# A change to a kernel

A Trainium2 kernel in raw Bass. Each change is traced through the code before it is run; then its result is given, and at the end why.

## The inputs

From the reference program:

~~~python
kernel_name = 'mk_conv_seq_d1_conv_nchw512_b19259'
_drawn_inputs = setup_inputs
def setup_inputs(seed: int = 0):
    np.random.seed(seed)
    _w = jnp.asarray
    def _rec_inputs():
        import jax
        import jax.numpy as jnp
        _gk = jax.random.key(seed)
        x = 7.22e-05 + 1 * jax.random.normal(jax.random.fold_in(_gk, 1), (16, 512, 32, 32), jnp.float32)
        return x
    x = _rec_inputs()
    def _L0_conv_setup():
        import jax, jax.numpy as jnp
        import numpy as np
        C = 512
        NUM_HEADS = 8
        HEAD_DIM = C // NUM_HEADS
        GROUPS = 32
        EPS = 1e-05
        def _group_norm(x, w, b):
            N, Cc, H, W = x.shape
            xg = x.reshape(N, GROUPS, Cc // GROUPS, H, W)
            mean = xg.mean(axis=(2, 3, 4), keepdims=True)
            var = xg.var(axis=(2, 3, 4), keepdims=True)
            xg = (xg - mean) * jax.lax.rsqrt(var + EPS)
            return xg.reshape(N, Cc, H, W) * w[None, :, None, None] + b[None, :, None, None]
        key = jax.random.key(seed)
        ks = jax.random.split(key, 7)
        N, H, W = (16, 32, 32)
        x = jax.random.normal(ks[0], (N, C, H, W), dtype=jnp.float32)
        norm_w = jax.random.normal(ks[1], (C,), dtype=jnp.float32) * 0.02 + 1.0
        norm_b = jax.random.normal(ks[2], (C,), dtype=jnp.float32) * 0.02
        qkv_w = jax.random.normal(ks[3], (3 * C, C), dtype=jnp.float32) * (1.0 / np.sqrt(C))
        qkv_b = jax.random.normal(ks[4], (3 * C,), dtype=jnp.float32) * 0.02
        proj_w = jax.random.normal(ks[5], (C, C), dtype=jnp.float32) * (1.0 / np.sqrt(C))
        proj_b = jax.random.normal(ks[6], (C,), dtype=jnp.float32) * 0.02
        return {'x': x, 'norm_w': norm_w, 'norm_b': norm_b, 'qkv_w': qkv_w, 'qkv_b': qkv_b, 'proj_w': proj_w, 'proj_b': proj_b}
    _L0_conv_all = _L0_conv_setup()
    _L0_conv_in = {k: v for k, v in _L0_conv_all.items() if k in ('norm_w', 'norm_b', 'qkv_w', 'qkv_b', 'proj_w', 'proj_b', )}
    del _L0_conv_all
    return {
        "x": x,
        "L0_conv_norm_w": _L0_conv_in["norm_w"],
        "L0_conv_norm_b": _L0_conv_in["norm_b"],
        "L0_conv_qkv_w": _L0_conv_in["qkv_w"],
        "L0_conv_qkv_b": _L0_conv_in["qkv_b"],
        "L0_conv_proj_w": _L0_conv_in["proj_w"],
        "L0_conv_proj_b": _L0_conv_in["proj_b"],
    }
def setup_inputs(seed=0):
    import zlib
    import numpy as np
    out = dict(_drawn_inputs(seed))
    spreads = {}
    factors = {'L0_conv_norm_w': 8.0,
     'L0_conv_qkv_b': 2.894,
     'L0_conv_proj_b': 21.776,
     'L0_conv_norm_b': 2.891}
    for name, (base, spread) in spreads.items():
        noise = np.random.default_rng([zlib.crc32(name.encode()), seed]).standard_normal(out[name].shape)
        drawn = base * np.exp(spread * noise) if base else spread * noise
        out[name] = jnp.asarray(drawn.astype(out[name].dtype))
    for name, factor in factors.items():
        out[name] = (out[name] * factor).astype(out[name].dtype)
    return out
~~~

## The kernel

This version passes the check below. Parts that the changes do not touch are left out, as marked.

~~~python
from contextlib import ExitStack
import concourse.bass as bass
from concourse import mybir
N_IMG, C, S = 16, 512, 1024
HEADS, D = 8, 64
P128 = 128
KT = C // P128
PAIRS = HEADS // 2
ST = S // P128
TILES = 2 * ST
GRP = 8
GW = 256
HALF = 512
# ... lines 14 to 31 stand in the diff
def qkv_at(q, has_next):
    j = found(QKV_SLOTS, q)
    return None if j is None or (j >= 18 and not has_next) else (j // CHUNKS + 1, j % CHUNKS)
# ... lines 35 to 41 stand in the diff
        if (j := qkv_at(q, has_next)) is not None and j[1] % 2 == 0:
            out.append(("qkv", j[0], j[1] // 2))
        if (c := proj_at(q, has_prev)) is not None and c % 2 == 0:
# ... lines 45 to 51 left out
def build(nc, x, wqkvT, bqkv, wpT, bp, gnw, gnb, ident_in, avg_in, out):
# ... lines 53 to 58 left out
    with ExitStack() as ctx:
        def sb(name, shape, dt=fp32):
            return ctx.enter_context(nc.sbuf_tensor(name, shape, dt))
        def sem(name):
            return ctx.enter_context(nc.semaphore(name))
# ... lines 64 to 66 left out
        Q = sb("Q", [P128, 2, 2, S], f32r)
        K = sb("K", [P128, 2, 2, 2, S], f32r)
        V = sb("V", [P128, 2, ST, 2, 2 * D], f32r)
# ... lines 70 to 72 left out
        a_hi = sb("a_hi", [P128, KT, S], f32r)
        a_lo = sb("a_lo", [P128, KT, S], f32r)
        x_t = sb("x_t", [P128, 2, S])
# ... lines 76 to 81 stand in the diff
        avg = sb("avg", [P128, P128])
        b_qkv = sb("b_qkv", [P128, 3 * PAIRS])
        b_p = sb("b_p", [P128, KT])
# ... lines 85 to 88 left out
        rcp = sb("rcp", [P128, TILES])
        rT = sb("rT", [TILES, P128])
        bn6 = sb("bn6", [P128, KT, 2, 6])
        gsum = sb("gsum", [P128, KT])
        gdev4 = sb("gdev4", [P128, KT, 4])
        gmean = sb("gmean", [P128, KT])
        gdev = sb("gdev", [P128, KT])
# ... lines 96 to 101 stand in the diff
        ps_t = ctx.enter_context(nc.psum_tensor("ps_t", [P128, S], fp32))
        ps_o = ctx.enter_context(nc.psum_tensor("ps_o", [P128, HALF], fp32))
        ps_f = ctx.enter_context(nc.psum_tensor("ps_f", [P128, HALF], fp32))
        scores_done = sem("scores_done")
        ptrans_done = sem("ptrans_done")
        pv_done = sem("pv_done")
        qkv_done = sem("qkv_done")
        vtrans_done = sem("vtrans_done")
        proj_done = sem("proj_done")
        rtrans_done = sem("rtrans_done")
# ... lines 112 to 118 stand in the diff
        h_hi_done = sem("h_hi_done")
# ... lines 120 to 126 stand in the diff
        rcopy_done = sem("rcopy_done")
        stat_done = sem("stat_done")
        gn_read = sem("gn_read")
        gn_done = sem("gn_done")
        h32_done = sem("h32_done")
        res_done = sem("res_done")
        w_lo_done = sem("w_lo_done")
# ... lines 134 to 139 stand in the diff
        half_set = sem("half_set")
        const_in = sem("const_in")
        w_raw_in = [sem(f"w_raw_in{i}") for i in range(4)]
# ... lines 143 to 148 stand in the diff
        res_in = [sem(f"res_in{i}") for i in range(RES)]
        res_out = [sem(f"res_out{i}") for i in range(RES)]
        block = ctx.enter_context(nc.Block())
        def over_images(eng, body):
            body(0, False, True)
            with eng.Fori(1, LAST) as n:
                body(n, True, True)
            body(LAST, True, False)
# ... lines 157 to 163 stand in the diff
            else:
                eng.wait_ge(proj_done, (n - 1) * PROJ + 2 * (kind[1] + 1))
        @block.sync
        def _(sp):
            sp.dma_start(ident[:], ident_in).then_inc(const_in, 16)
            sp.dma_start(avg[:], avg_in).then_inc(const_in, 16)
            sp.dma_start(b_qkv[:], bqkv).then_inc(const_in, 16)
            sp.dma_start(b_p[:], bp).then_inc(const_in, 16)
            sp.dma_start(gn_w[:], gnw).then_inc(const_in, 16)
            sp.dma_start(gn_b[:], gnb).then_inc(const_in, 16)
            def load_x(m, use):
                k, s = use % KT, use % 2
                if use in (0, 1):
                    if not (isinstance(m, int) and m == 0):
                        sp.wait_ge(h_lo_done, KT * m - 1 + use)
                elif use < 6:
                    sp.wait_ge(stat_done, KT * m + use - 1)
                else:
                    sp.wait_ge(h_lo_done, KT * m + use - 5)
                sp.dma_start(x_t[:, s, :], x[m, k * P128:(k + 1) * P128, :]).then_inc(x_in[s], 16)
            def load_w_raw(b):
# ... lines 185 to 190 left out
                if b >= 4:
                    sp.wait_ge(w_lo_done, b - 3)
                dst = prob[:, (b % 4) // 2, (b % 2) * HALF:(b % 2 + 1) * HALF]
                sp.dma_start(dst.rearrange("p (k o) -> p k o", k=KT),
                             src.rearrange("(k p) o -> p k o", p=P128)).then_inc(w_raw_in[b % 4], 16)
            def store_w(b):
                sp.wait_ge(w_hi_done, b + 1)
                sp.wait_ge(w_lo_done, b + 1)
                sp.dma_start(w_scr[b], w_stage(b).bitcast(fp32)).then_inc(w_stored[b % WSTAGE], 16)
# ... lines 200 to 215 stand in the diff
                return c % RES, m * (PROJ // RES) + c // RES + 1
            def load_res(m, c):
                s, uses = res_use(m, c)
                if not (isinstance(m, int) and m == 0 and c < RES):
                    sp.wait_ge(res_out[s], (uses - 1) * 16)
                mt, half = c // 2, c % 2
                sp.dma_start(res[:, s, :], x[m, mt * P128:(mt + 1) * P128, half * HALF:(half + 1) * HALF]
                             ).then_inc(res_in[s], 16)
            def store_res(m, c):
                s, _ = res_use(m, c)
                mt, half = c // 2, c % 2
                sp.wait_ge(res_done, m * PROJ + c + 1)
# ... lines 228 to 240 left out
            load_x(0, 7)
            for s in range(WSTAGE):
                sp.wait_ge(w_stored[s], 16 * (3 * PAIRS + KT) // WSTAGE)
# ... lines 244 to 252 stand in the diff
            def body(n, has_prev, has_next):
                blocks = block_list(has_prev, has_next)
                following = ([("qkv", 1, 0), ("qkv", 1, 1)] if has_next else [("proj", 0), ("proj", 1)])
                blocks_from = blocks + following
                def load_after(local):
# ... lines 258 to 263 left out
                    else:
                        slot = (16 * N_IMG - 4 + nxt - len(blocks)) % WRING
                    load_w(w_block(blocks_from[nxt]), slot)
# ... lines 267 to 283 stand in the diff
                            load_x(n + 1, k)
                        if (k := found(X_SLOTS, q)) is not None:
                            load_x(n + 1, KT + k)
            over_images(sp, body)
# ... lines 288 to 297 stand in the diff
            for s in range(RES):
# ... lines 299 to 304 stand in the diff
                    pe.wait_ge(*fill_free[0])
                fill_free[0] = freed_by
            def three_passes(w, hi, lo, cols):
                steps = [(k, wh, mov) for k in range(KT) for wh, mov in ((0, hi), (0, lo), (1, hi))]
                for j, (k, wh, mov) in enumerate(steps):
                    last = nc.tensor.matmul(ps_f[:], w_ring[:, w, wh, k, :], mov[:, k, cols],
                                            start=(j == 0), stop=(j == len(steps) - 1))
                return last
            def qkv_chunk(P, c, ring, loads):
# ... lines 314 to 320 stand in the diff
                pe.wait_ge(h_lo_done, (m + 1) * KT)
            def proj_chunk(m, c, ring, loads):
                if c == 0:
                    pe.wait_ge(a_hi_done, (m + 1) * PAIRS)
                    pe.wait_ge(a_lo_done, (m + 1) * PAIRS)
                if c % 2 == 0:
                    pe.wait_ge(w_in[ring], loads * 16)
                half = c % 2
                take_fill_bank((res_done, m * PROJ + c + 1))
# ... lines 330 to 356 stand in the diff
                        last = nc.tensor.matmul(ps_s[:, i % 2, half * HALF:(half + 1) * HALF],
                                                Q[:, par, hd, t * P128:(t + 1) * P128],
                                                K[:, par, hd, hl, half * HALF:(half + 1) * HALF],
                                                start=(hl == 0), stop=(hl == 1))
                last.then_inc(scores_done, 1)
# ... lines 362 to 368 stand in the diff
                    for j, pt in enumerate((pt_hi, pt_lo)):
                        last = nc.tensor.matmul(ps_o[:, 0:GW], V[:, par, t, g // 4, :], pt[:, g % 2, t, :],
                                                start=(t == 0 and j == 0), stop=(t == ST - 1 and j == 1))
# ... lines 372 to 424 stand in the diff
        @block.scalar
        def _(act):
            def exp_tile(P, par, i):
                act.wait_ge(max_done, P * TILES + i + 1)
                if i == 0 and not (isinstance(P, int) and P < 2):
                    act.wait_ge(rcp_done, P - 1)
                nc.scalar.activation(prob[:, i % 2, :], ps_s[:, i % 2, :], ACT.Exp, bias=nmax[:, i % 2:i % 2 + 1],
                                     accum_out=rsum[:, par, i:i + 1]).then_inc(exp_done, 1)
            def pt_hi_tile(P, i):
                act.wait_ge(ptrans_done, P * TILES + i + 1)
                g = i // 2
                if i % 2 == 0 and (g >= 2 or not (isinstance(P, int) and P == 0)):
# ... lines 437 to 458 stand in the diff
                    nc.scalar.copy(o_tmp[0:D, :], ps_o[D:P128, 0:GW]).then_inc(o_copy_done, 1)
                else:
                    nc.scalar.copy(o_tmp[D:P128, :], ps_o[0:D, 0:GW]).then_inc(o_copy_done, 1)
            def a_hi_pair(P, p):
                act.wait_ge(mul_done, P + 1)
                if p == 0 and not (isinstance(P, int) and P == 0):
                    act.wait_ge(proj_done, P * 2)
                nc.scalar.copy(a_hi[:, p, :], U[:, p, :]).then_inc(a_hi_done, 1)
            def h_hi_tile(m, k):
                act.wait_ge(h32_done, m * KT + k + 1)
                if k == 0 and not (isinstance(m, int) and m == 0):
                    act.wait_ge(qkv_done, m * PAIRS * CHUNKS)
                nc.scalar.copy(h_hi[:, k, :], x_t[:, k % 2, :]).then_inc(h_hi_done, 1)
# ... lines 472 to 479 left out
                              SCALE if is_q else 1.0).then_inc(w_hi_done, 1)
            for k in range(KT):
# ... lines 482 to 489 stand in the diff
                    p, i = q // TILES, q % TILES
                    P = n * PAIRS + p
                    if i + 1 < TILES:
                        exp_tile(P, p % 2, i + 1)
# ... lines 494 to 514 stand in the diff
        def _(dve):
            def as32(ap):
                return ap.bitcast(fp32)
            def max_tile(P, i):
                dve.wait_ge(scores_done, P * TILES + i + 1)
                nc.vector.tensor_reduce(nmax[:, i % 2:i % 2 + 1], ps_s[:, i % 2, :], AX, ALU.max,
                                        negate=True).then_inc(max_done, 1)
            def pt_lo_tile(P, i):
                dve.wait_ge(pt_hi_done, P * TILES + i + 1)
                g = i // 2
# ... lines 525 to 548 stand in the diff
                if g == 0 and not (isinstance(P, int) and P < PAIRS):
                    dve.wait_ge(a_lo_done, P - PAIRS + 1)
                own = slice(0, D) if g // 4 == 0 else slice(D, P128)
                nc.vector.tensor_tensor(U[own, p, (g % 4) * GW:(g % 4 + 1) * GW], ps_o[own, 0:GW], o_tmp[own, :],
                                        ALU.add).then_inc(o_add_done, 1)
            def recip(P, par):
                dve.wait_ge(exp_done, (P + 1) * TILES)
                if not (isinstance(P, int) and P == 0):
                    dve.wait_ge(rtrans_done, P)
                nc.vector.reciprocal(rcp[:], rsum[:, par, :]).then_inc(rcp_done, 1)
            def r_copy(P):
# ... lines 560 to 566 stand in the diff
                ins.then_inc(dve_step, 1)
                dve.wait_ge(dve_step, m * per + steps[0])
            GN_LINKS = 3 + 7
            def stats_tile(m, k):
                dve.wait_ge(x_in[k % 2], 16 * (m * KT + k // 2 + 1))
                for half in range(2):
                    ins = nc.vector.bn_stats(bn6[:, k, half, :], x_t[:, k % 2, half * HALF:(half + 1) * HALF])
                ins.then_inc(stat_done, 1)
            parts = bn6[:].rearrange("p k h (e f) -> p (k h e) f", f=3)
            means = parts[:, :, 1].rearrange("p (k e) -> p k e", e=4)
            def channel_means(m):
                dve.wait_ge(stat_done, (m + 1) * KT)
                nc.vector.tensor_reduce(gsum[:], means, AX, ALU.add).then_inc(gn_done, 1)
# ... lines 580 to 586 stand in the diff
                flat = gdev4[:].rearrange("p k e -> p (k e)")
                link(nc.vector.tensor_tensor(flat, flat, flat, ALU.mult), m, GN_LINKS)
                link(nc.vector.scalar_tensor_tensor(out=flat, in0=parts[:, :, 2], scalar=4.0 / S, in1=flat,
                                                    op0=ALU.mult, op1=ALU.add), m, GN_LINKS)
# ... lines 591 to 597 stand in the diff
                link(nc.vector.tensor_tensor(gvar[:], gvar[:], grs[:], ALU.mult), m, GN_LINKS)
                link(nc.vector.tensor_scalar(gvar[:], gvar[:], -0.5, 1.5, ALU.mult, ALU.add), m, GN_LINKS)
# ... lines 600 to 603 left out
            def h32_tile(m, k):
                dve.wait_ge(x_in[k % 2], 16 * (m * KT + 2 + k // 2 + 1))
                nc.vector.tensor_scalar(x_t[:, k % 2, :], x_t[:, k % 2, :], gn_a[:, k:k + 1], gn_c[:, k:k + 1],
                                        ALU.mult, ALU.add).then_inc(h32_done, 1)
            def proj_out(m, c):
                dve.wait_ge(proj_done, m * PROJ + c + 1)
                dve.wait_ge(res_in[c % RES], 16 * (m * (PROJ // RES) + c // RES + 1))
                nc.vector.scalar_tensor_tensor(out=res[:, c % RES, :], in0=ps_f[:], scalar=b_p[:, c // 2:c // 2 + 1],
                                               in1=res[:, c % RES, :], op0=ALU.add, op1=ALU.add).then_inc(res_done, 1)
            dve.wait_ge(const_in, 96)
            for p in range(PAIRS):
                last = nc.vector.tensor_scalar(b_qkv[:, 3 * p:3 * p + 1], b_qkv[:, 3 * p:3 * p + 1], SCALE, None, ALU.mult)
            last.then_inc(bias_done, 1)
            def w_lo(b):
                dve.wait_ge(w_hi_done, b + 1)
                src = prob[:, (b % 4) // 2, (b % 2) * HALF:(b % 2 + 1) * HALF]
                hi, lo = w_stage(b)[:, 0:HALF], w_stage(b)[:, HALF:]
                is_q = b < 3 * PAIRS and b % 3 == 0
                nc.vector.scalar_tensor_tensor(out=lo, in0=src, scalar=SCALE if is_q else 1.0, in1=as32(hi),
                                               op0=ALU.mult, op1=ALU.subtract).then_inc(w_lo_done, 1)
            for b in range(3 * PAIRS + KT):
# ... lines 625 to 627 left out
                if b == 10:
                    channel_means(0)
                    deviations(0)
                    group_variance(0)
# ... lines 632 to 684 stand in the diff
        def _(pool):
            def h_lo_tile(m, k):
# ... lines 687 to 723 stand in the diff
def kernel(x, L0_conv_norm_w, L0_conv_norm_b, L0_conv_qkv_w, L0_conv_qkv_b, L0_conv_proj_w, L0_conv_proj_b):
    import numpy as np
# ... lines 726 to 747 left out
~~~

## The check

Each version is built for the chip and then run in the instruction-level simulator with its race detector on. The run must end, and the outputs must be finite and agree with the reference within bounds. A version can fail by a data race, a semaphore race, a deadlock, NaN or inf, wrong values, a read of memory that it has not written, or a refusal by the build. The simulator fills memory that was never written with NaN and refuses most reads of bytes that still belong to an earlier tile. The race detector takes semaphore waits and drains, with what follows from them, as order. Queue order serves between TensorE's matmuls and transposes, except in the row-tile case below; on another engine it does not order a compute instruction's write after an earlier compute instruction's read, whatever the distance. It also counts as data races, when nothing orders them, two engines on one PSUM bank and 32-partition quadrant, reads included; two matmuls from different row tiles of one tiling mode into one bank and quadrant; and two Pool instructions in which different Q7 cores both read or both write the same 16 partitions, the cores being counted from each operand's start partition. A wait on an engine's compute instruction covers its earlier compute instructions. Most reads of SBUF or PSUM bytes last written under another tensor's name are refused, padding included.

## Change 1, to the kernel above

~~~diff
--- before.py
+++ after.py
@@ -14,18 +14,20 @@
 EPS = 1e-5
 SCALE = D ** -0.5
 CHUNKS = 6
+COLUMN = (1, 2, 0)
+PIECES = 4
 PROJ = 2 * KT
-RES = 4
+RES = 2
 WRING = 2
 WSTAGE = 8
 LAST = N_IMG - 1
-QKV_SLOTS = [16 * p + i for p in range(3) for i in (1, 3, 5, 7, 9, 11)] + [48 + i for i in (5, 6, 8, 9, 11, 13)]
-VT_SLOTS = [14, 30, 46, 63]
+QKV_SLOTS = [16 * p + i for p in range(3) for i in (1, 3, 5, 7, 9, 11)] + [48 + i for i in (5, 6, 7, 8, 10, 12)]
+VT_SLOTS = [16 * p + i for p in range(4) for i in (8, 10, 12, 14)]
 PROJ_SLOTS = [13, 15, 29, 31, 45, 47, 49, 51]
-STAT_SLOTS = [16, 18, 20, 22]
-GN_MEAN_SLOT, GN_VAR_SLOT = 24, 26
+STAT_SLOTS = [7, 9, 11, 13]
+GN_MEAN_SLOT, GN_VAR_SLOT = 18, 20
 NORM_SLOTS = [44, 46, 49, 51]
-A_HI_SLOTS = [6, 53, 55, 57]
+A_HI_SLOTS = [8, 53, 55, 57]
 X_SLOTS = [33, 34, 47, 50]
 def found(slots, q):
     return slots.index(q) if q in slots else None
@@ -35,7 +37,8 @@
 def proj_at(q, has_prev):
     return found(PROJ_SLOTS, q) if has_prev else None
 def vt_at(q, has_next):
-    return q in VT_SLOTS and (q != VT_SLOTS[-1] or has_next)
+    j = found(VT_SLOTS, q)
+    return None if j is None or (j >= 12 and not has_next) else (j // PIECES + 1, j % PIECES)
 def block_list(has_prev, has_next):
     out = []
     for q in range(PAIRS * TILES):
@@ -76,6 +79,7 @@
         U = sb("U", [P128, PAIRS, S])
         R = sb("R", [P128, S])
         v32 = sb("v32", [P128, S])
+        kq32 = sb("kq32", [P128, 2, HALF])
         o_tmp = sb("o_tmp", [P128, GW])
         res = sb("res", [P128, RES, HALF])
         ident = sb("ident", [P128, P128])
@@ -96,6 +100,7 @@
         gvar = sb("gvar", [P128, KT])
         grs = sb("grs", [P128, KT])
         m_half = sb("m_half", [P128, KT])
+        one = sb("one", [P128, 1])
         gn_a = sb("gn_a", [P128, KT])
         gn_c = sb("gn_c", [P128, KT])
         ps_s = ctx.enter_context(nc.psum_tensor("ps_s", [P128, 2, S], fp32))
@@ -112,7 +117,7 @@
         gavg_done = sem("gavg_done")
         exp_done = sem("exp_done")
         pt_hi_done = sem("pt_hi_done")
-        qkv_hi_done = sem("qkv_hi_done")
+        qkv32_done = sem("qkv32_done")
         v_hi_done = sem("v_hi_done")
         o_copy_done = sem("o_copy_done")
         a_hi_done = sem("a_hi_done")
@@ -120,7 +125,6 @@
         w_hi_done = sem("w_hi_done")
         max_done = sem("max_done")
         pt_lo_done = sem("pt_lo_done")
-        qk_lo_done = sem("qk_lo_done")
         v_lo_done = sem("v_lo_done")
         o_add_done = sem("o_add_done")
         rcp_done = sem("rcp_done")
@@ -134,6 +138,8 @@
         bias_done = sem("bias_done")
         dve_step = sem("dve_step")
         root_done = sem("root_done")
+        kq_hi_done = sem("kq_hi_done")
+        split_done = sem("split_done")
         mul_done = sem("mul_done")
         a_lo_done = sem("a_lo_done")
         h_lo_done = sem("h_lo_done")
@@ -143,6 +149,7 @@
         w_stored = [sem(f"w_stored{i}") for i in range(WSTAGE)]
         w_in = [sem(f"w_in{i}") for i in range(WRING)]
         k_copied = sem("k_copied")
+        q_moved = [sem(f"q_moved{i}") for i in range(2)]
         x_in = [sem(f"x_in{i}") for i in range(2)]
         r_out = sem("r_out")
         r_in = sem("r_in")
@@ -157,7 +164,7 @@
         def w_stage(b):
             return (a_hi, a_lo)[b // 4 % 2][:, b % 4, :]
         def w_block(kind):
-            return 3 * (kind[1] % PAIRS) + kind[2] if kind[0] == "qkv" else 3 * PAIRS + kind[1]
+            return 3 * (kind[1] % PAIRS) + COLUMN[kind[2]] if kind[0] == "qkv" else 3 * PAIRS + kind[1]
         def block_freed(eng, n, kind):
             if kind[0] == "qkv":
                 eng.wait_ge(qkv_done, (n * PAIRS + kind[1]) * CHUNKS + 2 * (kind[2] + 1))
@@ -200,16 +207,19 @@
             def load_w(b, slot):
                 sp.dma_start(w_ring[:, slot].rearrange("p a k o -> p (a k o)").bitcast(fp32), w_scr[b]).then_inc(w_in[slot], 16)
             def copy_k(P, par, half):
-                sp.wait_ge(qk_lo_done, P * 4 + 3 + half)
+                sp.wait_ge(split_done, P * 4 + 1 + half)
                 cols = slice(half * HALF, (half + 1) * HALF)
                 sp.dma_start(K[D:P128, par, 0, :, cols].bitcast(fp32), K[0:D, par, 0, :, cols].bitcast(fp32)).then_inc(k_copied, 16)
                 sp.dma_start(K[0:D, par, 1, :, cols].bitcast(fp32), K[D:P128, par, 1, :, cols].bitcast(fp32)).then_inc(k_copied, 16)
+            def move_q(P, par, half):
+                sp.wait_ge(split_done, P * 4 + 3 + half)
+                cols = slice(half * HALF, (half + 1) * HALF)
+                sp.dma_start(Q[D:P128, par, 0, cols].bitcast(fp32), kq32[0:D, half, :]).then_inc(q_moved[half], 16)
+                sp.dma_start(Q[0:D, par, 1, cols].bitcast(fp32), kq32[D:P128, half, :]).then_inc(q_moved[half], 16)
             def spread_r(P, par):
                 sp.wait_ge(rcopy_done, P + 1)
                 sp.dma_start(r_scr[par].rearrange("h (t s) -> (h t) s", s=P128), rT[:]).then_inc(r_out, 16)
                 sp.wait_ge(r_out, (P + 1) * 16)
-                if not (isinstance(P, int) and P == 0):
-                    sp.wait_ge(mul_done, P)
                 sp.dma_start(R[0:D, :], r_scr[par, 0:1, :].broadcast_to((D, S))).then_inc(r_in, 16)
                 sp.dma_start(R[D:P128, :], r_scr[par, 1:2, :].broadcast_to((D, S))).then_inc(r_in, 16)
             def res_use(m, c):
@@ -244,9 +254,11 @@
             for b in range(3):
                 if b >= WRING:
                     block_freed(sp, 0, ("qkv", 0, b - WRING))
-                load_w(b, b % WRING)
-            copy_k(0, 0, 0)
-            copy_k(0, 0, 1)
+                load_w(COLUMN[b], b % WRING)
+            for half in range(2):
+                copy_k(0, 0, half)
+            for half in range(2):
+                move_q(0, 0, half)
             for t in range(WRING):
                 block_freed(sp, 0, ("qkv", 0, 3 - WRING + t))
                 load_w(w_block(("qkv", 1, t)), (3 + t) % WRING)
@@ -267,17 +279,20 @@
                 for q in range(PAIRS * TILES):
                     p, i = q // TILES, q % TILES
                     P = n * PAIRS + p
-                    if i == 1 and (p > 0 or has_prev):
+                    if i == 2 and (p > 0 or has_prev):
                         spread_r(P - 1, (p - 1) % 2)
                     if (j := qkv_at(q - 1, has_next)) is not None and j[1] % 2 == 1:
                         load_after(blocks.index(("qkv", j[0], j[1] // 2)))
                     if (c := proj_at(q - 1, has_prev)) is not None and c % 2 == 1:
                         load_after(blocks.index(("proj", c // 2)))
-                    if (j := qkv_at(q - 2, has_next)) is not None and j[1] in (2, 3):
-                        copy_k(n * PAIRS + j[0], j[0] % 2, j[1] - 2)
+                    if (j := qkv_at(q - 2, has_next)) is not None:
+                        if j[1] < 2:
+                            copy_k(n * PAIRS + j[0], j[0] % 2, j[1])
+                        elif j[1] >= 4:
+                            move_q(n * PAIRS + j[0], j[0] % 2, j[1] - 4)
                     if (c := proj_at(q - 2, has_prev)) is not None:
                         store_res(n - 1, c)
-                    if (c := proj_at(q + 3, has_prev)) is not None:
+                    if (c := proj_at(q + 1, has_prev)) is not None:
                         load_res(n - 1, c)
                     if has_next:
                         if (k := found(STAT_SLOTS, q + 1)) is not None:
@@ -288,10 +303,11 @@
             spread_r(PAIRS * N_IMG - 1, 1)
             for c in range(RES):
                 load_res(LAST, c)
-            for m in range(WRING, KT):
-                block_freed(sp, LAST + 1, ("proj", m - WRING))
-                load_w(3 * PAIRS + m, (16 * N_IMG - 4 + m) % WRING)
             for c in range(PROJ):
+                m = c // 2 + WRING
+                if c % 2 == 1 and m < KT:
+                    block_freed(sp, LAST + 1, ("proj", c // 2))
+                    load_w(3 * PAIRS + m, (16 * N_IMG - 4 + m) % WRING)
                 store_res(LAST, c)
                 if c + RES < PROJ:
                     load_res(LAST, c + RES)
@@ -299,6 +315,7 @@
                 sp.wait_ge(res_out[s], 16 * N_IMG * PROJ // RES)
         @block.tensor
         def _(pe):
+            o_free = [None]
             fill_free = [None]
             def take_fill_bank(freed_by):
                 if fill_free[0] is not None:
@@ -314,7 +331,7 @@
                 if c % 2 == 0:
                     pe.wait_ge(w_in[ring], loads * 16)
                 half = c % 2
-                take_fill_bank((qk_lo_done, P * 4 + c + 1) if c < 4 else (qkv_hi_done, P * CHUNKS + c + 1))
+                take_fill_bank((qkv32_done, P * CHUNKS + c + 1))
                 three_passes(ring, h_hi, h_lo, slice(half * HALF, (half + 1) * HALF)).then_inc(qkv_done, 1)
             def h_ready(m):
                 pe.wait_ge(h_hi_done, (m + 1) * KT)
@@ -330,27 +347,27 @@
                 three_passes(ring, a_hi, a_lo, slice(half * HALF, (half + 1) * HALF)).then_inc(proj_done, 1)
             def group_average(m, step):
                 pe.wait_ge(gn_done, 2 * m + 1 + step)
-                take_fill_bank((gn_read, 2 * m + 1 + step))
-                nc.tensor.matmul(ps_f[:, 0:KT], avg[:], gsum[:], start=True, stop=True).then_inc(gavg_done, 1)
-            def transpose_v(P, tiles_before):
-                pe.wait_ge(qkv_hi_done, (P + 1) * CHUNKS)
-                if tiles_before is not None:
-                    pe.wait_ge(pt_lo_done, tiles_before)
-                for t in range(ST):
-                    last = nc.tensor.transpose(ps_t[:, t * P128:(t + 1) * P128], v32[:, t * P128:(t + 1) * P128], ident[:])
+                o_free[0] = (gn_read, 2 * m + 1 + step)
+                nc.tensor.matmul(ps_o[:, GW:GW + KT], avg[:], gsum[:], start=True, stop=True).then_inc(gavg_done, 1)
+            def transpose_v(P, piece):
+                pe.wait_ge(qkv32_done, P * CHUNKS + 3 + piece // 2)
+                o_free[0] = (v_lo_done, P * PIECES + piece + 1)
+                for j in range(2):
+                    t = 2 * piece + j
+                    last = nc.tensor.transpose(ps_o[:, GW + j * P128:GW + (j + 1) * P128], v32[:, t * P128:(t + 1) * P128], ident[:])
                 last.then_inc(vtrans_done, 1)
-            def transpose_p(P, i, v_before):
-                if v_before is not None:
-                    pe.wait_ge(v_lo_done, v_before)
-                elif i > 0 or not (isinstance(P, int) and P == 0):
+            def transpose_p(P, i):
+                if i > 0 or not (isinstance(P, int) and P == 0):
                     pe.wait_ge(pt_lo_done, P * TILES + i)
                 for t in range(ST):
                     last = nc.tensor.transpose(ps_t[:, t * P128:(t + 1) * P128], prob[:, i % 2, t * P128:(t + 1) * P128], ident[:])
                 last.then_inc(ptrans_done, 1)
             def scores(P, par, i):
                 if i == 0:
-                    pe.wait_ge(qk_lo_done, (P + 1) * 4)
                     pe.wait_ge(k_copied, (P + 1) * 64)
+                    pe.wait_ge(q_moved[0], (P + 1) * 32)
+                if i == ST // 2:
+                    pe.wait_ge(q_moved[1], (P + 1) * 32)
                 hd, t = i // ST, i % ST
                 for half in range(2):
                     for hl in range(2):
@@ -362,7 +379,10 @@
             def pv_group(P, par, g):
                 pe.wait_ge(pt_lo_done, P * TILES + 2 * g + 2)
                 if g == 0:
-                    pe.wait_ge(v_lo_done, P + 1)
+                    pe.wait_ge(v_lo_done, (P + 1) * PIECES)
+                if o_free[0] is not None:
+                    pe.wait_ge(*o_free[0])
+                    o_free[0] = None
                 if g > 0 or not (isinstance(P, int) and P == 0):
                     pe.wait_ge(o_add_done, P * GRP + g)
                 for t in range(ST):
@@ -372,53 +392,54 @@
                 last.then_inc(pv_done, 1)
             def transpose_r(P):
                 pe.wait_ge(rcp_done, P + 1)
-                take_fill_bank((rcopy_done, P + 1))
-                nc.tensor.transpose(ps_f[0:TILES, 0:P128], rcp[:], ident[:]).then_inc(rtrans_done, 1)
+                o_free[0] = (rcopy_done, P + 1)
+                nc.tensor.transpose(ps_o[0:TILES, GW:GW + P128], rcp[:], ident[:]).then_inc(rtrans_done, 1)
             pe.wait_ge(const_in, 96)
             group_average(0, 0)
+            pe.wait_ge(gn_read, 1)
             group_average(0, 1)
+            pe.wait_ge(gn_read, 2)
             h_ready(0)
             for c in range(CHUNKS):
                 qkv_chunk(0, c, c // 2 % WRING, c // 2 // WRING + 1)
-            transpose_v(0, None)
+            for piece in range(PIECES):
+                if piece > 0:
+                    pe.wait_ge(v_lo_done, piece)
+                transpose_v(0, piece)
             scores(0, 0, 0)
             scores(0, 0, 1)
             def body(n, has_prev, has_next):
-                fill_free[0] = (qkv_hi_done, (n * PAIRS + 1) * CHUNKS)
+                fill_free[0] = (qkv32_done, (n * PAIRS + 1) * CHUNKS)
+                o_free[0] = (v_lo_done, (n * PAIRS + 1) * PIECES)
                 blocks = block_list(has_prev, has_next)
                 for q in range(PAIRS * TILES):
                     p, i = q // TILES, q % TILES
                     P = n * PAIRS + p
-                    v_before = None
-                    if q == 0:
-                        v_before = P + 1
-                    elif vt_at(q - 1, has_next):
-                        v_before = n * PAIRS + VT_SLOTS.index(q - 1) + 2
                     pe.wait_ge(exp_done, P * TILES + i + 1)
                     if i + 2 < TILES:
                         scores(P, p % 2, i + 2)
                     elif p < PAIRS - 1 or has_next:
                         scores(P + 1, (p + 1) % 2, i + 2 - TILES)
-                    transpose_p(P, i, v_before)
+                    transpose_p(P, i)
+                    if i == 0 and (p > 0 or has_prev):
+                        pv_group(P - 1, (p - 1) % 2, GRP - 1)
+                        transpose_r(P - 1)
+                    if i > 0 and i % 2 == 0:
+                        pv_group(P, p % 2, i // 2 - 1)
                     if has_next and q in (GN_MEAN_SLOT, GN_VAR_SLOT):
                         group_average(n + 1, (GN_MEAN_SLOT, GN_VAR_SLOT).index(q))
-                    if i == 0 and (p > 0 or has_prev):
-                        transpose_r(P - 1)
-                        pv_group(P - 1, (p - 1) % 2, GRP - 1)
-                    if i > 0 and i % 2 == 0:
-                        pv_group(P, p % 2, i // 2 - 1)
+                    if (j := vt_at(q, has_next)) is not None:
+                        transpose_v(n * PAIRS + j[0], j[1])
                     if (j := qkv_at(q, has_next)) is not None:
                         if j == (PAIRS, 0):
                             h_ready(n + 1)
                         qkv_chunk(n * PAIRS + j[0], j[1], *block_use(n, blocks.index(("qkv", j[0], j[1] // 2))))
                     if (c := proj_at(q, has_prev)) is not None:
                         proj_chunk(n - 1, c, *block_use(n, blocks.index(("proj", c // 2))))
-                    if vt_at(q, has_next):
-                        transpose_v(n * PAIRS + VT_SLOTS.index(q) + 1, P * TILES + i + 1)
             over_images(pe, body)
             last_pair = PAIRS * N_IMG - 1
+            pv_group(last_pair, (PAIRS - 1) % 2, GRP - 1)
             transpose_r(last_pair)
-            pv_group(last_pair, (PAIRS - 1) % 2, GRP - 1)
             for c in range(PROJ):
                 u = 16 * N_IMG - 4 + c // 2
                 proj_chunk(LAST, c, u % WRING, u // WRING + 1)
@@ -437,22 +458,21 @@
                     act.wait_ge(pv_done, P * GRP + g - 1)
                 nc.scalar.copy(pt_hi[:, g % 2, :, (i % 2) * P128:(i % 2 + 1) * P128],
                                ps_t[:].rearrange("p (t s) -> p t s", s=P128)).then_inc(pt_hi_done, 1)
-            def qkv_hi(P, par, p, c):
+            def qkv32(P, p, c):
                 t, half = c // 2, c % 2
                 cols = slice(half * HALF, (half + 1) * HALF)
+                b = 3 * p + COLUMN[t]
                 act.wait_ge(qkv_done, P * CHUNKS + c + 1)
-                b = 3 * p + t
+                if t == 0 and not (isinstance(P, int) and P == 0):
+                    act.wait_ge(q_moved[half], P * 32)
                 if t == 2:
-                    nc.scalar.activation(v32[:, cols], ps_f[:], ACT.Identity, bias=b_qkv[:, b:b + 1]).then_inc(qkv_hi_done, 1)
-                    return
-                A = Q[0:D, par, 0, cols] if t == 0 else K[0:D, par, 0, 0, cols]
-                B = Q[D:P128, par, 1, cols] if t == 0 else K[D:P128, par, 1, 0, cols]
-                nc.scalar.activation(A, ps_f[0:D, :], ACT.Identity, bias=b_qkv[0:D, b:b + 1])
-                nc.scalar.activation(B, ps_f[D:P128, :], ACT.Identity, bias=b_qkv[D:P128, b:b + 1]).then_inc(qkv_hi_done, 1)
-            def v_hi(P, par):
-                act.wait_ge(vtrans_done, P + 1)
-                dst = V[:, par].rearrange("p t h c -> p (t h) c")[:, :, 0:D]
-                nc.scalar.copy(dst, ps_t[:].rearrange("p (a c) -> p a c", c=D)).then_inc(v_hi_done, 1)
+                    act.wait_ge(split_done, P * 4 + 1 + half)
+                nc.scalar.activation(v32[:, cols] if t == 1 else kq32[:, half, :], ps_f[:], ACT.Identity,
+                                     bias=b_qkv[:, b:b + 1]).then_inc(qkv32_done, 1)
+            def v_hi(P, par, piece):
+                act.wait_ge(vtrans_done, P * PIECES + piece + 1)
+                dst = V[:, par, 2 * piece:2 * piece + 2].rearrange("p t h c -> p (t h) c")[:, :, 0:D]
+                nc.scalar.copy(dst, ps_o[:, GW:2 * GW].rearrange("p (a c) -> p a c", c=D)).then_inc(v_hi_done, 1)
             def o_copy(P, g):
                 act.wait_ge(pv_done, P * GRP + g + 1)
                 if g // 4 == 0:
@@ -482,8 +502,9 @@
                 h_hi_tile(0, k)
             act.wait_ge(bias_done, 1)
             for c in range(CHUNKS):
-                qkv_hi(0, 0, 0, c)
-            v_hi(0, 0)
+                qkv32(0, 0, c)
+            for piece in range(PIECES):
+                v_hi(0, 0, piece)
             exp_tile(0, 0, 0)
             def body(n, has_prev, has_next):
                 for q in range(PAIRS * TILES):
@@ -494,21 +515,26 @@
                     elif p < PAIRS - 1 or has_next:
                         exp_tile(P + 1, (p + 1) % 2, i + 1 - TILES)
                     pt_hi_tile(P, i)
-                    if vt_at(q, has_next):
-                        o = VT_SLOTS.index(q) + 1
-                        v_hi(n * PAIRS + o, o % 2)
+                    if (j := vt_at(q - 1, has_next)) is not None:
+                        act.wait_ge(vtrans_done, (n * PAIRS + j[0]) * PIECES + j[1] + 1)
+                    if has_next and q - 1 in (GN_MEAN_SLOT, GN_VAR_SLOT):
+                        act.wait_ge(gavg_done, 2 * (n + 1) + 1 + (GN_MEAN_SLOT, GN_VAR_SLOT).index(q - 1))
                     if i == 1 and (p > 0 or has_prev):
+                        act.wait_ge(rtrans_done, P)
                         o_copy(P - 1, GRP - 1)
                     if i >= 3 and i % 2 == 1:
                         o_copy(P, (i - 3) // 2)
+                    if (j := vt_at(q - 1, has_next)) is not None:
+                        v_hi(n * PAIRS + j[0], j[0] % 2, j[1])
                     if (j := qkv_at(q - 1, has_next)) is not None:
-                        qkv_hi(n * PAIRS + j[0], j[0] % 2, j[0] % PAIRS, j[1])
+                        qkv32(n * PAIRS + j[0], j[0] % PAIRS, j[1])
                     if (k := found(A_HI_SLOTS, q)) is not None and (k > 0 or has_prev):
                         a_hi_pair(n * PAIRS + k - 1, (k - 1) % PAIRS)
                     if has_next and (k := found(NORM_SLOTS, q - 1)) is not None:
                         h_hi_tile(n + 1, k)
             over_images(act, body)
             last_pair = PAIRS * N_IMG - 1
+            act.wait_ge(rtrans_done, last_pair + 1)
             o_copy(last_pair, GRP - 1)
             a_hi_pair(last_pair, PAIRS - 1)
         @block.vector
@@ -525,24 +551,10 @@
                 cols = slice((i % 2) * P128, (i % 2 + 1) * P128)
                 nc.vector.tensor_tensor(pt_lo[:, g % 2, :, cols], ps_t[:].rearrange("p (t s) -> p t s", s=P128),
                                         as32(pt_hi[:, g % 2, :, cols]), ALU.subtract).then_inc(pt_lo_done, 1)
-            def qk_lo(P, par, p, c):
-                t, half = c // 2, c % 2
-                cols = slice(half * HALF, (half + 1) * HALF)
-                b = 3 * p + t
-                dve.wait_ge(qkv_hi_done, P * CHUNKS + c + 1)
-                low, up = slice(0, D), slice(D, P128)
-                for hd, own, other in ((0, low, up), (1, up, low)):
-                    if t == 0:
-                        dst, hi = Q[other, par, hd, cols], Q[own, par, hd, cols]
-                    else:
-                        dst, hi = K[own, par, hd, 1, cols], K[own, par, hd, 0, cols]
-                    last = nc.vector.scalar_tensor_tensor(out=dst, in0=ps_f[own, :], scalar=b_qkv[own, b:b + 1],
-                                                          in1=as32(hi), op0=ALU.add, op1=ALU.subtract)
-                last.then_inc(qk_lo_done, 1)
-            def v_lo(P, par):
-                dve.wait_ge(v_hi_done, P + 1)
-                both = V[:, par].rearrange("p t h c -> p (t h) c")
-                nc.vector.tensor_tensor(both[:, :, D:2 * D], ps_t[:].rearrange("p (a c) -> p a c", c=D),
+            def v_lo(P, par, piece):
+                dve.wait_ge(v_hi_done, P * PIECES + piece + 1)
+                both = V[:, par, 2 * piece:2 * piece + 2].rearrange("p t h c -> p (t h) c")
+                nc.vector.tensor_tensor(both[:, :, D:2 * D], ps_o[:, GW:2 * GW].rearrange("p (a c) -> p a c", c=D),
                                         as32(both[:, :, 0:D]), ALU.subtract).then_inc(v_lo_done, 1)
             def o_add(P, p, g):
                 dve.wait_ge(o_copy_done, P * GRP + g + 1)
@@ -560,7 +572,8 @@
                 dve.wait_ge(rtrans_done, P + 1)
                 if not (isinstance(P, int) and P == 0):
                     dve.wait_ge(r_out, P * 16)
-                nc.vector.tensor_copy(rT[:], ps_f[0:TILES, 0:P128]).then_inc(rcopy_done, 1)
+                    dve.wait_ge(mul_done, P)
+                nc.vector.tensor_copy(rT[:], ps_o[0:TILES, GW:GW + P128]).then_inc(rcopy_done, 1)
             steps = [0]
             def link(ins, m, per=24):
                 steps[0] += 1
@@ -580,7 +593,7 @@
             def deviations(m):
                 dve.wait_ge(gavg_done, 2 * m + 1)
                 steps[0] = 0
-                nc.vector.tensor_scalar(gmean[:], ps_f[:, 0:KT], 0.25, None, ALU.mult).then_inc(gn_read, 1)
+                nc.vector.tensor_scalar(gmean[:], ps_o[:, GW:GW + KT], 0.25, None, ALU.mult).then_inc(gn_read, 1)
                 dve.wait_ge(gn_read, 2 * m + 1)
                 every = gmean[:].rearrange("p (k o) -> p k o", o=1).broadcast_to((P128, KT, 4))
                 link(nc.vector.tensor_tensor(gdev4[:], means, every, ALU.subtract), m, GN_LINKS)
@@ -591,7 +604,7 @@
                 nc.vector.tensor_reduce(gsum[:], gdev4[:], AX, ALU.add).then_inc(gn_done, 1)
             def group_variance(m):
                 dve.wait_ge(gavg_done, 2 * m + 2)
-                nc.vector.tensor_scalar(gvar[:], ps_f[:, 0:KT], 0.25, EPS, ALU.mult, ALU.add).then_inc(gn_read, 1)
+                nc.vector.tensor_scalar(gvar[:], ps_o[:, GW:GW + KT], 0.25, EPS, ALU.mult, ALU.add).then_inc(gn_read, 1)
             def coefficients(m):
                 dve.wait_ge(root_done, m + 1)
                 link(nc.vector.tensor_tensor(gvar[:], gvar[:], grs[:], ALU.mult), m, GN_LINKS)
@@ -632,53 +645,50 @@
                     coefficients(0)
             for k in range(KT):
                 h32_tile(0, k)
-            dve.wait_ge(bias_done, 1)
-            for c in range(4):
-                qk_lo(0, 0, 0, c)
-            v_lo(0, 0)
+            for piece in range(PIECES):
+                v_lo(0, 0, piece)
             max_tile(0, 0)
             max_tile(0, 1)
             def body(n, has_prev, has_next):
                 for q in range(PAIRS * TILES):
                     p, i = q // TILES, q % TILES
                     P = n * PAIRS + p
+                    if i == TILES - 1:
+                        recip(P, p % 2)
                     if i + 2 < TILES:
                         max_tile(P, i + 2)
                     elif p < PAIRS - 1 or has_next:
                         max_tile(P + 1, i + 2 - TILES)
                     pt_lo_tile(P, i)
-                    if vt_at(q, has_next):
-                        o = VT_SLOTS.index(q) + 1
-                        v_lo(n * PAIRS + o, o % 2)
+                    j = vt_at(q - 1, has_next)
+                    if j is not None:
+                        dve.wait_ge(v_hi_done, (n * PAIRS + j[0]) * PIECES + j[1] + 1)
                     if i == 1 and (p > 0 or has_prev):
                         o_add(P - 1, (p - 1) % PAIRS, GRP - 1)
+                        r_copy(P - 1)
                     if i >= 3 and i % 2 == 1:
                         o_add(P, p, (i - 3) // 2)
-                    if (j := qkv_at(q - 1, has_next)) is not None and j[1] < 4:
-                        qk_lo(n * PAIRS + j[0], j[0] % 2, j[0] % PAIRS, j[1])
+                    if j is not None:
+                        v_lo(n * PAIRS + j[0], j[0] % 2, j[1])
                     if (c := proj_at(q - 1, has_prev)) is not None:
                         proj_out(n - 1, c)
-                    if i == 0 and (p > 0 or has_prev):
-                        r_copy(P - 1)
-                    if i == TILES - 1:
-                        recip(P, p % 2)
                     if has_next:
                         if (k := found(STAT_SLOTS, q)) is not None:
                             stats_tile(n + 1, k)
                             if k == KT - 1:
                                 channel_means(n + 1)
-                        if q == GN_MEAN_SLOT:
+                        if q == GN_MEAN_SLOT + 1:
                             deviations(n + 1)
-                        if q == GN_VAR_SLOT:
+                        if q == GN_VAR_SLOT + 1:
                             group_variance(n + 1)
-                        if q == GN_VAR_SLOT + 1:
+                        if q == GN_VAR_SLOT + 2:
                             coefficients(n + 1)
                         if (k := found(NORM_SLOTS, q)) is not None:
                             h32_tile(n + 1, k)
             over_images(dve, body)
             last_pair = PAIRS * N_IMG - 1
+            o_add(last_pair, PAIRS - 1, GRP - 1)
             r_copy(last_pair)
-            o_add(last_pair, PAIRS - 1, GRP - 1)
             for c in range(PROJ):
                 proj_out(LAST, c)
         @block.gpsimd
@@ -687,37 +697,60 @@
                 pool.wait_ge(h_hi_done, m * KT + k + 1)
                 nc.gpsimd.tensor_tensor(h_lo[:, k, :], x_t[:, k % 2, :], h_hi[:, k, :].bitcast(fp32),
                                         ALU.subtract).then_inc(h_lo_done, 1)
+                pool.wait_ge(h_lo_done, m * KT + k + 1)
+            def split_kq(P, par, c):
+                t, half = c // 2, c % 2
+                cols = slice(half * HALF, (half + 1) * HALF)
+                pool.wait_ge(qkv32_done, P * CHUNKS + c + 1)
+                rows = (slice(0, D), slice(D, P128))
+                hi = [Q[rows[hd], par, hd, cols] if t == 2 else K[rows[hd], par, hd, 0, cols] for hd in range(2)]
+                count = P * 4 + (c if c < 2 else c - 2) + 1
+                for hd in range(2):
+                    ins = nc.gpsimd.tensor_tensor(hi[hd], kq32[rows[hd], half, :], one[rows[hd], :].broadcast_to((D, HALF)),
+                                                  ALU.mult)
+                ins.then_inc(kq_hi_done, 1)
+                pool.wait_ge(kq_hi_done, count)
+                for hd in range(2):
+                    lo = kq32[rows[hd], half, :] if t == 2 else K[rows[hd], par, hd, 1, cols]
+                    ins = nc.gpsimd.tensor_tensor(lo, kq32[rows[hd], half, :], hi[hd].bitcast(fp32), ALU.subtract)
+                ins.then_inc(split_done, 1)
+                pool.wait_ge(split_done, count)
             def divide_pair(P, p):
                 pool.wait_ge(r_in, (P + 1) * 32)
                 pool.wait_ge(o_add_done, (P + 1) * GRP)
                 nc.gpsimd.tensor_tensor(U[:, p, :], U[:, p, :], R[:], ALU.mult).then_inc(mul_done, 1)
+                pool.wait_ge(mul_done, P + 1)
             def a_lo_pair(P, p):
                 pool.wait_ge(a_hi_done, P + 1)
                 nc.gpsimd.tensor_tensor(a_lo[:, p, :], U[:, p, :], a_hi[:, p, :].bitcast(fp32),
                                         ALU.subtract).then_inc(a_lo_done, 1)
+                pool.wait_ge(a_lo_done, P + 1)
             def root(m):
                 pool.wait_ge(gn_read, 2 * m + 2)
                 nc.gpsimd.tensor_tensor(grs[:], gvar[:], m_half[:], ALU.pow).then_inc(root_done, 1)
+                pool.wait_ge(root_done, m + 1)
+            nc.gpsimd.memset(one[:], 1.0)
             nc.gpsimd.memset(m_half[:], -0.5).then_inc(half_set, 1)
             pool.wait_ge(half_set, 1)
             root(0)
             for k in range(KT):
                 h_lo_tile(0, k)
+            for c in (0, 1, 4, 5):
+                split_kq(0, 0, c)
             def body(n, has_prev, has_next):
-                P = n * PAIRS
-                if has_prev:
-                    divide_pair(P - 1, PAIRS - 1)
-                    a_lo_pair(P - 1, PAIRS - 1)
-                divide_pair(P, 0)
-                if has_next:
-                    root(n + 1)
-                divide_pair(P + 1, 1)
-                if has_next:
-                    for k in range(KT):
+                for q in range(PAIRS * TILES):
+                    p, i = q // TILES, q % TILES
+                    P = n * PAIRS + p
+                    if has_next and (k := found(NORM_SLOTS, q - 1)) is not None:
                         h_lo_tile(n + 1, k)
-                divide_pair(P + 2, 2)
-                for p in range(PAIRS - 1):
-                    a_lo_pair(P + p, p)
+                    if (j := qkv_at(q - 1, has_next)) is not None and j[1] not in (2, 3):
+                        split_kq(n * PAIRS + j[0], j[0] % 2, j[1])
+                    if i == 4 and (p > 0 or has_prev):
+                        divide_pair(P - 1, (p - 1) % PAIRS)
+                    if (k := found(A_HI_SLOTS, q)) is not None and (k > 0 or has_prev):
+                        a_lo_pair(n * PAIRS + k - 1, (k - 1) % PAIRS)
+                    if has_next and q == GN_VAR_SLOT + 1:
+                        root(n + 1)
             over_images(pool, body)
             divide_pair(PAIRS * N_IMG - 1, PAIRS - 1)
             a_lo_pair(PAIRS * N_IMG - 1, PAIRS - 1)
~~~

### Trace

1. Hunks in order.
 - Constants: `COLUMN`, `PIECES`, `RES` 4→2, new slot lists; `vt_at` returns (pair, piece).
 - SBUF `kq32`, `one`; semaphores `qkv32_done`, `kq_hi_done`, `split_done`, `q_moved[2]`; `qkv_hi_done` and `qk_lo_done` removed.
 - SP: `w_block` permuted, `copy_k` on `split_done`, new `move_q`, `spread_r` loses its `mul_done` wait, load and tail order changed.
 - PE: averages, V transposes and the reciprocal transpose move to `ps_o[:, GW:]`, guarded by `o_free`.
 - ACT: `qkv32`, `v_hi` by pieces, waits before `o_copy`.
 - DVE: `qk_lo` gone, `v_lo` by pieces, `r_copy` takes the `mul_done` wait, order changed.
 - Pool: `split_kq`, a self-wait after each operation, slot-driven body.

2. Block order. Chunks 0,1 are K, 2,3 V, 4,5 Q. The bias index `b = 3 * p + COLUMN[t]` and the weight `3 * (kind[1] % PAIRS) + COLUMN[kind[2]]` agree. The prologue loads `COLUMN[b]` = 1,2,0 into slots 0,1,0; PE uses `c // 2 % WRING` = 0,1,0. Closed.

3. Space: `res` shrinks from 8192 to 4096 bytes, `kq32` adds 4096, `one` adds 4 before padding. Net growth is tiny.

4. Does PE write the upper half of the `ps_o` bank while ACT or DVE reads the lower half? Take pair P, i=8: `pv_group(P, 3)` then `transpose_v(.., 0)`. ACT at i=9 waits `vtrans_done` before `o_copy(P, 3)`, then runs `v_hi`. DVE at i=9 waits `v_hi_done` first, so neither ACT read overlaps `o_add` or `v_lo`. PE at i=10 waits `o_free = (v_lo_done, ...)` and `o_add_done P*8+4`. The bank is free before each new write. The Trainium skill's PSUM page counts reads against reads as collisions, and these waits cover that too.

5. The same at i=0/1/2: `pv_group(P-1, 7)`, `transpose_r(P-1)`; ACT waits `rtrans_done, P`, then copies; DVE does `o_add`, which waits `o_copy_done`, then `r_copy`; PE at i=2 waits `rcopy_done P`. For averages: q=18 is i=2 of p=1, after `pv_group(P,0)`. ACT at 19 waits `gavg_done 2(n+1)+1`, DVE does `o_add` then `deviations`, and PE at 20 waits `gn_read 2m+1`. At q=20 the second average needs `gn_done 2m+2` from DVE slot 19. Closed. At the Fori boundary, piece 3 of slot 62 is pending, and `o_free[0] = (v_lo_done, (n * PAIRS + 1) * PIECES)` restores exactly that count; n=0 matches the prologue's 4. In the last image the tail runs pv group 7, then `transpose_r`, with ACT waiting `rtrans_done`.

6. Do upper-half starts destroy PV accumulation? `first_mm` clears bits over the whole bank, but each PV group is 16 consecutive matmuls and everything else comes after its stop. Data survives, since only bits are cleared. Closed.

7. `v32` timing. V chunks are at i=5,7 (55,56 for p=3); pieces at 8,10,12,14. Pieces 0,1 wait count +3, pieces 2,3 count +4. At q=56 PE's piece 0 waits for chunk 2, which ACT copies in slot 56 after `pt_hi_tile(56)`; PE's `transpose_p` for 56 is already issued. No cycle. Overwriting `v32` for the next pair follows ACT's wait for piece 3 in slot 15. `V[par]` was last read by `pv_group(P-1, 7)` at i=0, before `vtrans_done` at i=8.

8. `kq32`. K chunk half h waits `q_moved[h] >= P*32`, so the older Q low DMAs have read it. Q chunk waits `split_done P*4+1+h`, the K split of that half. Counts for c=0,1,4,5 are 1,2,3,4, matching `copy_k` (1+half) and `move_q` (3+half). The low write of Q into `kq32` is in place after `kq_hi_done`; `move_q` waits for it. `one` is written by the memset before `half_set`, and that wait covers it.

9. Is `scores` reading before its data? i=0 waits `k_copied (P+1)*64`: four DMAs of 16, all required. `q_moved[0] (P+1)*32` covers columns 0:512 of both heads, and the Pool high writes through `split_done`. i=4 (`ST // 2`) waits `q_moved[1]`, when t becomes 4. Later tiles inherit both. Rewriting `Q` and `K` for P+1 begins after a chunk that PE issued behind the last scores of P-1; matmuls complete in program order by the Trainium skill's TensorE page. Closed.

10. Pool cores: 64-row operands starting at 64 are counted from core 0, whereas 128-row operands put core 4 there. Every Pool operation now ends with a wait on its own count; inside `split_kq` the two heads occupy disjoint partitions and the high/low steps are separated. No Pool pair is left exposed. All operands are SBUF, and the output dtype f32r was already used by `h_lo`. The DMA puts an unrounded Q low part into f32r storage; it is already a small residual, so rounding at the matmul is negligible.

11. `R`: `spread_r` no longer waits `mul_done`, but it waits `rcopy_done P+1`, whose instruction waited `mul_done P` and `r_out P*16`. Pool's divide for P-1 is at i=4 of pair P, `r_copy(P)` at i=1 of P+1. No cycle: SP i=2 → Pool i=4 → ACT a_hi at slot 8.

12. `U`: `o_add` for p=3, g=0 at slot 51 waits `a_lo_done 4n`, produced at slot 8. For p=0 it needs slot 53 of the previous image. `proj` slot 13 needs all four; Pool slot 8 supplies the last. Closed.

13. `RES=2`: c=4..7 loads at 44,46,48,50, stores at 47,49,51,53. Load c=6 at 48 needs store c=4 at 47; load c=7 at 50 needs store 49. `PROJ // RES` =4 keeps counts. Tail: at c=1 SP waits `proj_done` for chunk 1, which needs only `res_done` of chunk 0; at c=3 chunk 3 needs residual 2, loaded at c=0, and weight block 2, loaded at c=1. No deadlock.

14. Stats: loads at 6,8,10,12, use 2 waits stat 1 (slot 7). Coefficients at 22 follow Pool's root at 21. `h_lo` at 45,47,50,52 feeds loads at 47 and 50 and `h_ready` at 53. Chunk 4 of slot 58 is split at 59, moved at 60 and needed at 62. DVE `recip` at i=15 waits exp 15, issued by ACT in slot 14 after max 15 in DVE slot 13. Closed.

15. Ranking: no fault was found. The riskiest new access is the shared `ps_o` bank, closed by ACT's `vtrans_done`/`rtrans_done`/`gavg_done` waits, DVE's `v_hi_done` wait before `o_add`, and PE's `pe.wait_ge(*o_free[0])`. Some doubt remains about left-out lines (the body of `load_after`). The forecast is a pass.

Verdict before the run: it passes the check (chance of passing: 84 in 100).

### Result

The version passed the check.

## Why change 1 passed

A near version failed with a data race:

~~~text
PsumBankConflict: PSUM bank conflict (core 0): Activation READ(ps_o) and the earlier PE WRITE(ps_o) both use PSUM bank 6, partitions 0-31, and nothing orders them: the earlier instruction is PE instruction #27136 and engine Activation is only synchronized with PE instructions through #27135.
Prior Instruction I-7103 :  PE Matmult wait:S[rcp_done]>=64 out=[dt.float32@ps_o_set+256:[[512, 16], [1, 128]]] in=[dt.float32@ident_set:[[128, 128], [1, 128]], dt.float32@rcp_set:[[16, 128], [1, 16]]] start_tensor_calc=True stop_tensor_calc=True is_transpose=True tile_size=(128, 32) tile_position=(0, 0)  update:S[rtrans_done]++1
[cut]
~~~

From that version to this one (the hunks that bear on the fault; 8 others are left out):

~~~diff
--- before.py
+++ after.py
@@ -530,4 +535,5 @@
             over_images(act, body)
             last_pair = PAIRS * N_IMG - 1
+            act.wait_ge(rtrans_done, last_pair + 1)
             o_copy(last_pair, GRP - 1)
             a_hi_pair(last_pair, PAIRS - 1)
~~~

The riskiest place is the end of the program, where the reciprocal transpose now shares the `ps_o` bank with the last PV group. PE issues `pv_group(last_pair, ...)`, then `transpose_r(last_pair)`. ACT's `o_copy(last_pair, GRP - 1)` waits only for `pv_done`, which says nothing about the later transpose. The added `act.wait_ge(rtrans_done, last_pair + 1)` closes this.

The near version lacks that line. Its message names the pair: an Activation read of `ps_o`, and PE instruction #27136 with `rcp_done>=64`, so P = 63, the last pair. ACT was synchronized only through #27135, which fits the last matmul of the PV group. The transpose writes 16 partitions and the copy reads `ps_o[0:D, 0:GW]`; both lie in quadrant 0-31 of bank 6. Different columns do not help. The rule, bank by quadrant, is in the check, the message and the PSUM page.

Inside the body, `pt_hi_tile(P, 1)` already waits for a `transpose_p` that PE issues behind `transpose_r(P - 1)`. The tail has no such later transpose. In the kernel before change 1 the reciprocal went to `ps_f`, another bank. DVE is safe too: `o_add` waits for `o_copy_done`, and `r_copy` follows it on the same engine.

On a chip. No chip run of this version is shown, and a pass in the simulator leaves that open.

The trace in hindsight. The forecast was right. Step 5 decided it: "In the last image the tail runs pv group 7, then `transpose_r`, with ACT waiting `rtrans_done`". Step 13 is false in "chunk 3 needs residual 2 ... and weight block 2": chunk 3 uses block 3 // 2 = 1; block 2 serves chunks 4 and 5. No deadlock follows either way. Step 10 is false in "Every Pool operation now ends with a wait on its own count": `memset(one[:], 1.0)` has no increment and is covered by the `half_set` wait after the next memset. Step 10's f32r remarks rested on the left-out `h_lo` declaration and a guess that the rounding is negligible. The pass settles that within the check, and the doubt about the left-out `load_after` lines.

To carry over. When a result moves into a PSUM bank that other engines already read, check that each reader waits for the newest write in that bank and quadrant, or that the write waits for the reader, and that reads there by two engines are ordered too. Check the loop's tail separately, since a later wait that covers the body may be absent there.
